# A change to a kernel

A Trainium2 kernel in raw Bass. Each change is traced through the code before it is run; then its result is given, and at the end why.

## The inputs

From the reference program:

~~~python
kernel_name = 'mk_prb_d1_jaxref_r8_6be1d0'
_drawn_inputs = setup_inputs
def setup_inputs(seed: int=0):
    np.random.seed(seed)
    _w = jnp.asarray
    def _L0_attn_setup():
        import jax, jax.numpy as jnp
        import numpy as np
        import math
        HIDDEN = 128
        HEADS = 16
        HEAD_DIM = HIDDEN // HEADS
        B, S = (2, 256)
        def _xavier(key, shape):
            fan_in, fan_out = (shape[1], shape[0])
            limit = math.sqrt(6.0 / (fan_in + fan_out))
            return jax.random.uniform(key, shape, jnp.float32, -limit, limit)
        key = jax.random.key(seed)
        ks = jax.random.split(key, 5)
        x = jax.random.normal(ks[0], (B, S, HIDDEN), jnp.float32)
        Wq = _xavier(ks[1], (HIDDEN, HIDDEN))
        Wk = _xavier(ks[2], (HIDDEN, HIDDEN))
        Wv = _xavier(ks[3], (HIDDEN, HIDDEN))
        Wo = _xavier(ks[4], (HIDDEN, HIDDEN))
        bq = jnp.zeros((HIDDEN,), jnp.float32)
        bk = jnp.zeros((HIDDEN,), jnp.float32)
        bv = jnp.zeros((HIDDEN,), jnp.float32)
        bo = jnp.zeros((HIDDEN,), jnp.float32)
        return {'x': x, 'Wq': Wq, 'bq': bq, 'Wk': Wk, 'bk': bk, 'Wv': Wv, 'bv': bv, 'Wo': Wo, 'bo': bo}
    _L0_attn_in = _L0_attn_setup()
    def _L0_ffn_setup():
        import jax, jax.numpy as jnp
        import numpy as np
        key = jax.random.key(seed)
        k1, k2, k3 = jax.random.split(key, 3)
        B, T, D, E = (4, 256, 128, 8)
        x = jax.random.normal(k1, (B, T, D), dtype=jnp.float32)
        gate_w = jax.random.normal(k2, (E, D), dtype=jnp.float32) * (1.0 / np.sqrt(D))
        bound = float(np.sqrt(6.0 / (D + D)))
        We = jax.random.uniform(k3, (E, D, D), dtype=jnp.float32, minval=-bound, maxval=bound)
        return {'x': x, 'gate_w': gate_w, 'We': We}
    _L0_ffn_in = _L0_ffn_setup()
    _d = {'L0_attn_x': _L0_attn_in['x'], 'L0_attn_Wq': _L0_attn_in['Wq'], 'L0_attn_bq': _L0_attn_in['bq'], 'L0_attn_Wk': _L0_attn_in['Wk'], 'L0_attn_bk': _L0_attn_in['bk'], 'L0_attn_Wv': _L0_attn_in['Wv'], 'L0_attn_bv': _L0_attn_in['bv'], 'L0_attn_Wo': _L0_attn_in['Wo'], 'L0_attn_bo': _L0_attn_in['bo'], 'L0_ffn_gate_w': _L0_ffn_in['gate_w'], 'L0_ffn_We': _L0_ffn_in['We']}
    _x0 = _d['L0_attn_x']
    _d['L0_attn_x'] = jax.random.normal(jax.random.fold_in(jax.random.key(seed), 1), (32, 256, 128), dtype=_x0.dtype)
    del _x0
    return _d
def setup_inputs(seed=0):
    import zlib
    import numpy as np
    out = dict(_drawn_inputs(seed))
    spreads = {'L0_attn_bq': (0.0, 0.582),
     'L0_attn_bk': (0.0, 0.8),
     'L0_attn_bv': (0.0, 0.1),
     'L0_attn_bo': (0.0, 0.1)}
    factors = {}
    for name, (base, spread) in spreads.items():
        noise = np.random.default_rng([zlib.crc32(name.encode()), seed]).standard_normal(out[name].shape)
        drawn = base * np.exp(spread * noise) if base else spread * noise
        out[name] = jnp.asarray(drawn.astype(out[name].dtype))
    for name, factor in factors.items():
        out[name] = (out[name] * factor).astype(out[name].dtype)
    return out
~~~

## The kernel

This version passes the check below. Parts that the changes do not touch are left out, as marked.

~~~python
from contextlib import ExitStack
import concourse.bass as bass
from concourse import mybir
FP32 = mybir.dt.float32
BF16 = mybir.dt.bfloat16
FP32R = mybir.dt.float32r
U32 = mybir.dt.uint32
ALU = mybir.AluOpType
ACT = mybir.ActivationFunctionType
AX = mybir.AxisListType
NSEQ, S, D = 32, 256, 128
H, HD = 16, 8
E = 8
P = 128
QT = S // P
NB = 4
PRE, NXT = 2, 3
PARTS = 3
PART_ROWS = PARTS * HD
MAX_PARTS = 2
MAX_ROW = PARTS * PART_ROWS
ZERO_ROWS = HD
MASK_ROW = MAX_ROW + ZERO_ROWS
STEPS = 3
MASK_ROWS = -(-P // STEPS)
ALL_ROWS = MASK_ROW + MASK_ROWS
HALF = P // 2
HG = 4
NG = H // HG
ITEMS = 3 * NG
LAG = 4
VW = 32
VGRP = 2
OW = HD + 1
VG = D + E
EH = 4
SCALE = float(HD) ** -0.5
EPS = 1e-5
TINY, MASKED, FIRST_STEP = -23, 27, 64
A_STEPS = [2.0 ** (FIRST_STEP - i * (MASKED - TINY)) for i in range(STEPS)]
B_STEPS = [-(2.0 ** (MASKED - FIRST_STEP + i * (MASKED - TINY))) for i in range(STEPS)]
HIGH_BITS = 0xFFFFF000
GAP, TOTAL, GATES, SHARE, WEIGHT = range(1, 6)
SUM_Q0, SUM_Q1, PAIRS, FOURS, RESULT = range(1, 6)
def head(grp, c):
    return (grp // VGRP) * VGRP * HG + c * VGRP + grp % VGRP
def stand_alone(eng, passed):
    eng.sem_inc(passed, 1)
class Seq:
    def __init__(self, i, c):
        self.i, self.c = i, c
    def __add__(self, k):
        return Seq(self.i, self.c + k)
    @property
    def n(self):
        return self.i * NB + self.c
    @property
    def buf(self):
        return self.c % NB
    @property
    def turn(self):
        return self.i + self.c // NB
    @property
    def none(self):
        return isinstance(self.i, int) and self.n < 0
def upto(seq, per=1, k=None, unit=1):
    return 0 if seq.none else (seq.n * per + (per if k is None else k)) * unit
def bass_block(nc, x, wq, wk, bq, bk, wv, bv, wo, bo, gate, we, out):
    ctx = ExitStack()
    with ctx:
        def sb(name, shape, dt=FP32):
            return ctx.enter_context(nc.sbuf_tensor(name, shape, dt))
        def sbs(name, shape, dt=FP32, n=NB):
            return [sb(f"{name}{b}", shape, dt) for b in range(n)]
        def pb(name):
            return ctx.enter_context(nc.psum_tensor(name, [P, 512], FP32))
        def sem(name):
            return ctx.enter_context(nc.semaphore(name))
        def sems(*names):
            return [sem(n) for n in names]
# ... lines 81 to 83 left out
        we_hl = sb("we_hl", [P, 2, E, D], FP32R)
        wvg_sb = sb("wvg_sb", [P, VG])
        wo_sb = sb("wo_sb", [P, D])
        we_sb = sb("we_sb", [P, E, D])
        bv_sb = sb("bv_sb", [P, 1])
        bv_wide = sb("bv_wide", [P, P])
        bias_out = sb("bias_out", [P, D])
        ident = sb("ident", [P, P])
        q_steps = sb("q_steps", [P, P], BF16)
        k_steps = sb("k_steps", [P, P], BF16)
# ... lines 94 to 101 left out
        qstack = sbs("qstack", [P, H, S], BF16)
        kstack = sbs("kstack", [P, H, S], BF16)
# ... lines 104 to 113 left out
        w_high = sb("w_high", [P, E, D])
        parts = sb("parts", [P, 2, PARTS, S], BF16)
        rest = sb("rest", [P, 2, S])
# ... lines 117 to 139 left out
        scoreT_ps = [pb(f"scoreT_ps{b}") for b in range(2)]
        oT_ps = pb("oT_ps")
        m0, m1, m2 = pb("m0"), pb("m1"), pb("m2")
        moe_ps = [m1, m2]
        scratch = [nc.dram_tensor(f"scratch{b}", [3 * PARTS, P, S], BF16, kind="Internal").ap() for b in range(NB)]
        ld_qk, ld_bqk, ld_w, ld_we, ld_bias, pool_const, dve_const, pe_bias, dve_bias = sems(
            "ld_qk", "ld_bqk", "ld_w", "ld_we", "ld_bias", "pool_const", "dve_const", "pe_bias", "dve_bias")
        dve_stack, pool_fill, pool_zero, dve_zero, dve_weights, act_weights = sems(
            "dve_stack", "pool_fill", "pool_zero", "dve_zero", "dve_weights", "act_weights")
        dma_fill = {b: sem(f"dma_fill{b}") for b in range(PRE, NB)}
        dma_first = sem("dma_first")
        pool_steps, ld_zero = sems("pool_steps", "ld_zero")
        dma_x = sems(*(f"dma_x{b}" for b in range(NB)))
        dma_scratch_q, dma_scratch_k = sems("dma_scratch_q", "dma_scratch_k")
        dma_stack = sems(*(f"dma_stack{b}" for b in range(NB)))
        dma_max, dma_out = sems("dma_max", "dma_out")
        dve_stats, dve_mv, pool_eps, pool_rstd, xn_done = sems("dve_stats", "dve_mv", "pool_eps", "pool_rstd", "xn_done")
        pe_xnT, act_xnT, dve_halves, act_high, pool_xb = sems("pe_xnT", "act_xnT", "dve_halves", "act_high", "pool_xb")
        pe_qk, act_part1, dve_rest, act_part2, pool_part3 = sems("pe_qk", "act_part1", "dve_rest", "act_part2", "pool_part3")
        pe_score, dve_max, pe_mT, act_mT, dve_mT = sems("pe_score", "dve_max", "pe_mT", "act_mT", "dve_mT")
        pe_vg, act_v, dve_top, dve_index, dve_hit, act_gate, dve_total, pool_gate = sems(
            "pe_vg", "act_v", "dve_top", "dve_index", "dve_hit", "act_gate", "dve_total", "pool_gate")
        pe_scoreT, act_exp, pe_pv, act_oT = sems("pe_scoreT", "act_exp", "pe_pv", "act_oT")
        pe_moe, dve_lower, act_upper, pool_sum = sems("pe_moe", "dve_lower", "act_upper", "pool_sum")
        pe_o, dve_den, dve_o, pe_oTn, act_oTn, pe_y, dve_out = sems(
            "pe_o", "dve_den", "dve_o", "pe_oTn", "act_oTn", "pe_y", "dve_out")
        dve_passed, pe_passed, sp_passed, pool_passed = sems("dve_passed", "pe_passed", "sp_passed", "pool_passed")
        NSTACK = 6
        NQK, NW, CONSTS = 2, 4, 8
        x_t = x.rearrange("(s q p) d -> s p q d", q=QT, p=P)
        out_t = out.rearrange("(s q p) d -> s p q d", q=QT, p=P)
        def over_slots(slot):
            for s in range(NSEQ + 2):
                slot(Seq(0, s), s)
        def has(s, k):
            return 0 <= s + k < NSEQ
        def behind(t, s, n):
            k = -1 if n >= LAG else -2
            return (t + k, (n - LAG) % ITEMS) if has(s, k) else (None, None)
        block = ctx.enter_context(nc.Block())
        @block.sync
        def _(sp):
            sp.dma_start(x_sb[0][:], x_t[0]).then_inc(dma_x[0], 16)
            sp.dma_start(wqk_sb[:, 0, :], wq).then_inc(ld_qk, 16)
            sp.dma_start(wqk_sb[:, 1, :], wk).then_inc(ld_qk, 16)
            sp.dma_start(x_sb[1][:], x_t[1]).then_inc(dma_x[1], 16)
            sp.dma_start(bqk_sb[:, 0:1], bq.unsqueeze(1)).then_inc(ld_bqk, 16)
            sp.dma_start(bqk_sb[:, 1:2], bk.unsqueeze(1)).then_inc(ld_bqk, 16)
            sp.wait_ge(pool_const, 1)
            for b in range(NB):
# ... lines 190 to 194 left out
            sp.dma_start(wvg_sb[:, D:VG], gate).then_inc(ld_w, 16)
            sp.dma_start(bias_out[:], bo.unsqueeze(0).to_broadcast([P, D])).then_inc(ld_bias, 16)
            sp.dma_start(we_sb[:], we.rearrange("e d m -> d e m")).then_inc(ld_we, 16)
            sp.dma_start(x_sb[3][:], x_t[3]).then_inc(dma_x[3], 16)
            def store(fin):
                sp.wait_ge(dve_out, upto(fin))
                sp.dma_start(out_t[fin.n], out_sb[:]).then_inc(dma_out, 16)
            def stacks(pre, s):
                last = pre + (-NB)
                scr = scratch[pre.buf]
                sp.wait_ge(act_part1, upto(pre))
                sp.wait_ge(act_part2, upto(pre, per=2))
                sp.dma_start(scr[2 * PARTS + 1:].rearrange("a r t -> r a t"), parts[:, 1, 0:PARTS - 1]).then_inc(dma_scratch_k, 16)
                sp.wait_ge(pool_part3, upto(pre, per=2, k=1))
                sp.dma_start(scr[0:PARTS].rearrange("a r t -> r a t"), parts[:, 0]).then_inc(dma_scratch_q, 16)
                sp.wait_ge(pool_part3, upto(pre, per=2))
                sp.dma_start(scr[PARTS + 1:2 * PARTS + 1].rearrange("a r t -> r a t"), parts[:, 1]).then_inc(dma_scratch_k, 16)
                sp.wait_ge(pe_scoreT, upto(last, per=ITEMS))
                sp.wait_ge(pe_score, upto(last, per=ITEMS))
                stand_alone(sp, sp_passed)
                if s < 0:
                    sp.wait_ge(dve_stack, 2 * (s + PRE + 1))
                    sp.wait_ge(ld_zero, 16 * NB)
                rows = scr.rearrange("a (d h) t -> (a d) h t", h=H)
                qs, ks = qstack[pre.buf], kstack[pre.buf]
                def load(heads, sem):
                    sp.wait_ge(dma_scratch_q, upto(pre, unit=16))
                    for r in range(PARTS):
                        n = PART_ROWS + (ZERO_ROWS if r == PARTS - 1 else 0)
                        sp.dma_start(qs[r * PART_ROWS:r * PART_ROWS + n, heads], rows[0:n, heads]).then_inc(sem, 16)
                    sp.wait_ge(dma_scratch_k, upto(pre, per=2, unit=16))
                    for r in range(PARTS):
                        turned = PART_ROWS + ZERO_ROWS + r * HD
                        sp.dma_start(ks[r * PART_ROWS:(r + 1) * PART_ROWS, heads],
                                     rows[turned:turned + PART_ROWS, heads]).then_inc(sem, 16)
                if s == -PRE:
                    load(slice(0, H // 2), dma_first)
                    load(slice(H // 2, H), dma_stack[pre.buf])
                else:
                    load(slice(0, H), dma_stack[pre.buf])
            def slot(t, s):
                if has(s, -3):
                    store(t + (-3))
                if has(s, -1):
                    m = t + (-1)
                    sp.wait_ge(dve_mT, upto(m))
                    for part in range(MAX_PARTS):
                        sp.dma_start(qstack[m.buf][MAX_ROW + part:MAX_ROW + part + 1], mT[:, part]).then_inc(dma_max, 16)
                if has(s, NB):
                    new = t + NB
                    sp.wait_ge(xn_done, upto(t))
                    sp.wait_ge(pool_xb, upto(t))
                    sp.dma_start(x_sb[new.buf][:], x_t[new.n]).then_inc(dma_x[new.buf], 16)
                if has(s, PRE):
                    stacks(t + PRE, s)
            for s in range(-PRE, 0):
                stacks(Seq(0, s + PRE), s)
            for b in range(PRE, NB):
                sp.dma_start(qstack[b][MASK_ROW:ALL_ROWS], qstack[0][MASK_ROW:ALL_ROWS]).then_inc(dma_fill[b], 16)
                sp.dma_start(kstack[b][MAX_ROW:ALL_ROWS], kstack[0][MAX_ROW:ALL_ROWS]).then_inc(dma_fill[b], 16)
            over_slots(slot)
            store(Seq(0, NSEQ - 1))
            sp.wait_ge(dma_out, upto(Seq(0, NSEQ - 1), unit=16))
        @block.gpsimd
        def _(pool):
            g = nc.gpsimd
            def spread(nxt):
                pool.wait_ge(dve_mv, upto(nxt))
                stand_alone(pool, pool_passed)
                g.tensor_scalar(var_eps[:], mv[:, :, 1], 1.0, EPS, ALU.mult, ALU.add).then_inc(pool_eps, 1)
                pool.wait_ge(pool_eps, upto(nxt))
                pool.wait_ge(xn_done, upto(nxt + (-1)))
                stand_alone(pool, pool_passed)
                g.tensor_tensor(rstd[:], var_eps[:], minus_half[:], ALU.pow).then_inc(pool_rstd, 1)
# ... lines 269 to 273 left out
                for q in range(QT):
                    ins = g.tensor_scalar(xn[:, q, :], x_sb[nxt.buf][:, q, :], mv[:, q, 0:1], rstd[:, q:q + 1],
                                          ALU.subtract, ALU.mult)
                ins.then_inc(xn_done, 1)
            def part3(pre):
                for c in range(2):
                    pool.wait_ge(act_part2, upto(pre, per=2, k=c + 1))
                    pool.wait_ge(dma_scratch_q, upto(pre + (-1), unit=16))
                    pool.wait_ge(dma_scratch_k, upto(pre + (-1), per=2, unit=16))
                    g.tensor_tensor(parts[:, c, 2, :], rest[:, c, :], parts[:, c, 1, :], ALU.subtract).then_inc(pool_part3, 1)
            def mask_step(i):
                g.affine_select(out=k_steps[:], in_=k_steps[:], compare_op=ALU.is_gt, fill=B_STEPS[i],
                                base=1 + i - STEPS * MASK_ROW, pattern=[[-1, P]], channel_multiplier=STEPS).then_inc(pool_steps, 1)
                pool.wait_ge(pool_steps, 2 * i + 1)
                g.affine_select(out=q_steps[:], in_=q_steps[:], compare_op=ALU.not_equal, fill=A_STEPS[i],
                                base=STEPS * MASK_ROW - i, pattern=[[1, P]], channel_multiplier=-STEPS).then_inc(pool_steps, 1)
                pool.wait_ge(pool_steps, 2 * i + 2)
            def fill_vaug(b):
                g.memset(vaug[b][:], 0.0).then_inc(pool_zero, 1)
                pool.wait_ge(pool_zero, 1 + b)
                vv = vaug[b][:].rearrange("p q h c -> p (q h c)")
                ins = g.memset(bass.AP(tensor=vv.tensor, offset=vv.offset + HD,
                                       ap=[list(vv.ap[0]), [VGRP * VW, QT * H // VGRP], [VW + OW, VGRP]]), 1.0)
                ins.then_inc(pool_fill, 1)
            def sum_tile(m, q):
                pool.wait_ge(dve_lower, upto(m, per=2, k=q + 1))
                pool.wait_ge(act_upper, upto(m, per=2, k=q + 1))
                g.tensor_tensor(fours[:, :, q, :], lower[:, :, q, :], upper[:, :, q, :], ALU.add).then_inc(pool_sum, 1)
            def gates(t, k):
                if k == GAP:
# ... lines 304 to 317 left out
                if k == WEIGHT:
                    pool.wait_ge(pool_gate, upto(t, per=WEIGHT, k=SHARE))
                    pool.wait_ge(dve_lower, upto(t + (-NB), per=2))
                    pool.wait_ge(act_upper, upto(t + (-NB), per=2))
                    ins = g.tensor_tensor(weight[t.buf][:], share[:, :, 0], share[:, :, 1], ALU.add)
                ins.then_inc(pool_gate, 1)
            def slot(t, s):
                fin = t + (-2)
                for n in range(ITEMS):
                    if n == 0 and has(s, 0):
                        pool.wait_ge(dma_x[t.buf], 16 * (t.turn + 1))
                        if s == 0:
                            pool.wait_ge(dve_bias, 1)
                        g.tensor_tensor(xb[t.buf][:], x_sb[t.buf][:],
                                        bias_out[:].unsqueeze(1).to_broadcast([P, QT, D]), ALU.add).then_inc(pool_xb, 1)
                    if n == 0 and has(s, -2):
                        sum_tile(fin, 1)
                    if n == 1 and has(s, -2):
                        pool.wait_ge(pool_sum, upto(fin, per=RESULT, k=SUM_Q1))
                        g.tensor_tensor(pairs[:], fours[:, 0:2], fours[:, 2:4], ALU.add).then_inc(pool_sum, 1)
                    if n == 2 and has(s, 0):
                        gates(t, GAP)
                    if n == 3 and has(s, -2):
                        pool.wait_ge(pool_sum, upto(fin, per=RESULT, k=PAIRS))
                        g.tensor_tensor(mixed[:], pairs[:, 0], pairs[:, 1], ALU.add).then_inc(pool_sum, 1)
                    if n == 4 and has(s, PRE):
                        part3(t + PRE)
                    if n == 5 and has(s, -2):
                        pool.wait_ge(pool_sum, upto(fin, per=RESULT, k=FOURS))
                        pool.wait_ge(pool_xb, upto(fin))
                        pool.wait_ge(dve_out, upto(fin + (-1)))
                        g.tensor_tensor(res[:], mixed[:], xb[fin.buf][:], ALU.add).then_inc(pool_sum, 1)
                    if n == 5 and has(s, 0):
                        gates(t, TOTAL)
                    if n == 5 and has(s, NXT):
                        normalise(t + NXT)
                    if n == 7 and has(s, 0):
                        gates(t, GATES)
                        gates(t, SHARE)
                        gates(t, WEIGHT)
                    if n == 7 and has(s, -1):
                        sum_tile(t + (-1), 0)
# ... lines 360 to 366 left out
            g.iota(expert_no[:], pattern=[[1, E]], base=0, channel_multiplier=0).then_inc(pool_const, 1)
            g.memset(q_steps[:], 0.0).then_inc(pool_const, 1)
            g.memset(k_steps[:], 0.0).then_inc(pool_const, 1)
            pool.wait_ge(pool_const, CONSTS)
            mask_step(0)
            mask_step(1)
            spread(Seq(0, 0))
            mask_step(2)
            g.affine_select(out=k_steps[:], in_=k_steps[:], compare_op=ALU.is_ge, fill=1.0,
                            base=-MASK_ROW, pattern=[[0, P]], channel_multiplier=1).then_inc(pool_steps, 1)
            fill_vaug(0)
            spread(Seq(0, 1))
            fill_vaug(1)
            part3(Seq(0, 0))
            spread(Seq(0, 2))
            fill_vaug(2)
            part3(Seq(0, 1))
            fill_vaug(3)
            over_slots(slot)
        @block.scalar
        def _(act):
            a = nc.scalar
            def take_exp(f, k):
                grp, j = k // 3, k % 3
                pr = probs[grp]
                act.wait_ge(pe_scoreT, upto(f, per=ITEMS, k=k + 1))
                if j == 0:
                    act.wait_ge(pe_pv, upto(f + (-1), per=NG, k=grp + 1))
                if j < 2:
                    o = pr[:, 0:3:2, 2 * j:2 * j + 2, :].rearrange("p b h c -> p h b c")
# ... lines 397 to 401 left out
            def take_values(t, s):
                act.wait_ge(pe_vg, upto(t))
                act.wait_ge(dve_index, upto(t + (-1)))
                a.copy(logits[:], m1[:, 0:QT * VG].rearrange("p (q c) -> p q c", q=QT)[:, :, D:VG])
                act.wait_ge(pe_pv, upto(t + (-NB), per=NG))
                if s < NB:
                    act.wait_ge(pool_fill, 1 + s)
                for q in range(QT):
                    v = vaug[t.buf][:, q].rearrange("p h c -> p (h c)")
# ... lines 411 to 415 left out
            def part1(pre):
                act.wait_ge(pe_qk, upto(pre))
                act.wait_ge(dma_scratch_q, upto(pre + (-1), unit=16))
                act.wait_ge(dma_scratch_k, upto(pre + (-1), per=2, unit=16))
                for c in range(2):
                    ins = a.activation(parts[:, c, 0, :], m2[:, c * S:(c + 1) * S], ACT.Identity, bias=bqk_sb[:, c:c + 1])
                ins.then_inc(act_part1, 1)
            def part2(pre):
                for c in range(2):
                    act.wait_ge(dve_rest, upto(pre, per=2, k=c + 1))
                    a.copy(parts[:, c, 1, :], rest[:, c, :]).then_inc(act_part2, 1)
            def copy_input(nxt):
                act.wait_ge(pe_xnT, upto(nxt))
                a.copy(xnT[nxt.buf][:], m1[:, 0:S]).then_inc(act_xnT, 1)
            def round_input(nxt):
                act.wait_ge(dve_halves, upto(nxt, per=2, k=1))
                act.wait_ge(pe_moe, upto(nxt + (-NB), per=4))
                a.copy(xnT_hl[nxt.buf][:, 0], xnT_high[:]).then_inc(act_high, 1)
# ... lines 434 to 441 left out
            def slot(t, s):
                mix, fin = t + (-1), t + (-2)
                for n in range(ITEMS):
                    if n == 1 and has(s, 0):
                        take_values(t, s)
                    if n == 1 and has(s, -1):
                        act.wait_ge(pe_mT, upto(mix))
                        act.wait_ge(dma_max, upto(mix + (-1), per=MAX_PARTS, unit=16))
                        a.copy(mT[:, 0], m0[0:H, 0:S]).then_inc(act_mT, 1)
                    if n == 2 and has(s, PRE):
                        part1(t + PRE)
                    if n == 6 and has(s, -2):
                        act.wait_ge(pe_pv, upto(fin, per=NG))
                        act.wait_ge(pe_o, upto(fin + (-1)))
                        a.copy(oT[:].rearrange("p r t -> p (r t)"), oT_ps[:]).then_inc(act_oT, 1)
                    if n == 11 and has(s, NXT):
                        copy_input(t + NXT)
                    if n == 11 and has(s, -1):
                        upper_experts(mix, 1)
                    if n == 11 and has(s, NXT):
                        round_input(t + NXT)
                    f, k = behind(t, s, n)
                    if f:
                        take_exp(f, k)
                    if n == 3 and has(s, PRE):
                        part2(t + PRE)
                    if n == 3 and has(s, 0):
                        act.wait_ge(pool_gate, upto(t, per=WEIGHT, k=GAP))
                        act.wait_ge(pool_gate, upto(t + (-1), per=WEIGHT, k=GATES))
                        a.activation(numer[:, :, 1], gap[:], ACT.Exp).then_inc(act_gate, 1)
                    if n == 5 and has(s, -1):
                        upper_experts(mix, 0)
                    if n == 10 and has(s, -2):
                        act.wait_ge(pe_oTn, upto(fin))
                        act.wait_ge(pe_y, upto(fin + (-1)))
                        a.copy(oTn[:], m0[:, 0:S]).then_inc(act_oTn, 1)
            act.wait_ge(pool_const, 2)
            a.activation(table_load[:], minus_half[:], ACT.Exp)
            act.wait_ge(dve_weights, 1)
            a.copy(wqk_hl[:, 0], w_high[:, 0:2]).then_inc(act_weights, 1)
            for k in range(NXT):
                round_input(Seq(0, k))
                act.wait_ge(dve_halves, upto(Seq(0, k), per=2))
                copy_input(Seq(0, k))
                if k == 0:
                    act.wait_ge(ld_bqk, 16 * 2)
                if k < PRE:
                    part1(Seq(0, k))
                    part2(Seq(0, k))
            act.wait_ge(dve_weights, 3)
            a.copy(we_hl[:, 0], w_high[:]).then_inc(act_weights, 1)
            over_slots(slot)
        @block.vector
        def _(dve):
            v = nc.vector
            def take_max(t, n):
                dve.wait_ge(pe_score, upto(t, per=ITEMS, k=n + 1))
                grp, j = n // 3, n % 3
                if j == 0:
                    o, w = negmax[t.buf][:, 0, head(grp, 0):head(grp, HG - 1) + 1:VGRP], HG
                else:
# ... lines 503 to 506 left out
            def best_experts(t):
                dve.wait_ge(act_v, upto(t))
                dve.wait_ge(pool_gate, upto(t + (-1), per=WEIGHT, k=GAP))
                stand_alone(dve, dve_passed)
                for q in range(QT):
                    ins = v.max(top[:, q, :], logits[:, q, :])
                ins.then_inc(dve_top, 1)
            def best_numbers(t):
                dve.wait_ge(dve_top, upto(t))
                dve.wait_ge(dve_hit, upto(t + (-1)))
                stand_alone(dve, dve_passed)
                for q in range(QT):
                    ins = v.max_index(topi[:, q, :], top[:, q, :], logits[:, q, :])
                ins.then_inc(dve_index, 1)
            def hits(t):
                dve.wait_ge(dve_index, upto(t))
                dve.wait_ge(pool_gate, upto(t + (-1), per=WEIGHT, k=SHARE))
                v.tensor_tensor(hit[:], expert_no[:].unsqueeze(1).unsqueeze(1).to_broadcast([P, QT, 2, E]),
                                topi[:, :, 0:2].unsqueeze(3).to_broadcast([P, QT, 2, E]), ALU.is_equal).then_inc(dve_hit, 1)
            def total(t):
                dve.wait_ge(pool_gate, upto(t, per=WEIGHT, k=TOTAL))
                v.reciprocal(rtotal[:], egap1[:]).then_inc(dve_total, 1)
            def lower_experts(m, q):
                dve.wait_ge(pe_moe, upto(m, per=4, k=2 * q + 1))
                dve.wait_ge(pool_gate, upto(m, per=WEIGHT))
                dve.wait_ge(pool_sum, upto(m + (-1), per=RESULT, k=q + 1))
                v.tensor_tensor(lower[:, :, q, :], m1[:].rearrange("p (e m) -> p e m", e=EH),
                                weight[m.buf][:, q, 0:EH].unsqueeze(2).to_broadcast([P, EH, D]),
                                ALU.mult).then_inc(dve_lower, 1)
            def outputs(first, width):
                o = m0[:, first:QT * S]
                return bass.AP(tensor=o.tensor, offset=o.offset,
                               ap=[list(o.ap[0]), [VW, QT * H // VGRP], [OW, VGRP], [1, width]])
            def high_half(full, high):
                return v.tensor_scalar(high.bitcast(U32), full.bitcast(U32), HIGH_BITS, None, ALU.bitwise_and)
            def low_half(full, high, low):
                return v.tensor_tensor(low, full, high, ALU.subtract)
            def halve_input(nxt, s):
                if s < 0:
                    dve.wait_ge(pe_xnT, upto(nxt))
                else:
                    dve.wait_ge(act_xnT, upto(nxt))
                dve.wait_ge(act_high, upto(nxt + (-1)))
                high_half(m1[:, 0:S], xnT_high[:]).then_inc(dve_halves, 1)
                dve.wait_ge(dve_halves, upto(nxt, per=2, k=1))
                dve.wait_ge(pe_moe, upto(nxt + (-NB), per=4))
                low_half(m1[:, 0:S], xnT_high[:], xnT_hl[nxt.buf][:, 1]).then_inc(dve_halves, 1)
            def measure(nxt):
                dve.wait_ge(dma_x[nxt.buf], 16 * (nxt.turn + 1))
                dve.wait_ge(dve_mv, upto(nxt + (-1)))
                stand_alone(dve, dve_passed)
                for q in range(QT):
                    ins = v.bn_stats(stats[:, q, :], x_sb[nxt.buf][:, q, :])
                ins.then_inc(dve_stats, 1)
            def moments(nxt):
                dve.wait_ge(dve_stats, upto(nxt))
                dve.wait_ge(xn_done, upto(nxt + (-1)))
                stand_alone(dve, dve_passed)
                for q in range(QT):
                    ins = v.bn_aggr(mv[:, q, :], stats[:, q, :])
                ins.then_inc(dve_mv, 1)
            def take_rest(pre):
                dve.wait_ge(act_part1, upto(pre))
                dve.wait_ge(pool_part3, upto(pre + (-1), per=2))
                for c in range(2):
                    v.scalar_tensor_tensor(rest[:, c, :], m2[:, c * S:(c + 1) * S], bqk_sb[:, c:c + 1],
                                           parts[:, c, 0, :], ALU.add, ALU.subtract).then_inc(dve_rest, 1)
            def slot(t, s):
                mix, fin = t + (-1), t + (-2)
                for n in range(ITEMS):
                    if has(s, 0):
                        take_max(t, n)
                    if n == 1 and has(s, NXT):
                        measure(t + NXT)
                    if n == 1 and has(s, -1):
                        dve.wait_ge(act_mT, upto(mix))
                        v.tensor_tensor(mT[:, 1], m0[0:H, 0:S], mT[:, 0], ALU.subtract).then_inc(dve_mT, 1)
                    if n == 2 and has(s, NXT):
                        moments(t + NXT)
                    if n == 2 and has(s, 0):
                        best_experts(t)
                    if n == 2 and has(s, PRE):
                        take_rest(t + PRE)
                    if n == 4 and has(s, 0):
                        best_numbers(t)
                    if n == 5 and has(s, 0):
                        hits(t)
                    if n == 6 and has(s, -1):
                        lower_experts(mix, 0)
                    if n == 6 and has(s, 0):
                        total(t)
                    if n == 8 and has(s, -2):
                        dve.wait_ge(pe_o, upto(fin))
                        ins = v.reciprocal(rden[:].rearrange("p q (c j) -> p (q c) j", j=VGRP), outputs(HD, 1)[:, :, :, 0])
                        ins.then_inc(dve_den, 1)
                    if n == 9 and has(s, -2):
                        dve.wait_ge(dve_den, upto(fin))
                        dve.wait_ge(pe_oTn, upto(fin + (-1)))
                        ins = v.tensor_tensor(o_sb[:].rearrange("p q (c j d) -> p (q c) j d", j=VGRP, d=HD), outputs(0, HD),
                                              rden[:].rearrange("p q (c j) -> p (q c) j", j=VGRP).unsqueeze(3).to_broadcast(
                                                  [P, QT * H // VGRP, VGRP, HD]), ALU.mult)
                        ins.then_inc(dve_o, 1)
                    if n == 9 and has(s, -1):
                        lower_experts(mix, 1)
                    if n == 11 and has(s, NXT):
                        halve_input(t + NXT, s)
                    if n == 11 and has(s, -2):
                        dve.wait_ge(pe_y, upto(fin))
                        dve.wait_ge(pool_sum, upto(fin, per=RESULT))
                        dve.wait_ge(dma_out, upto(fin + (-1), unit=16))
                        v.tensor_tensor(out_sb[:].rearrange("p q d -> p (q d)"), m0[:, 0:S],
                                        res[:].rearrange("p q d -> p (q d)"), ALU.add).then_inc(dve_out, 1)
            def first_normalised(nxt):
                dve.wait_ge(pool_rstd, upto(nxt))
                dve.wait_ge(pe_xnT, upto(nxt + (-1)))
                stand_alone(dve, dve_passed)
                for q in range(QT):
                    ins = v.tensor_scalar(xn[:, q, :], x_sb[nxt.buf][:, q, :], mv[:, q, 0:1], rstd[:, q:q + 1],
                                          ALU.subtract, ALU.mult)
                ins.then_inc(xn_done, 1)
            def fill_stack(stack, steps):
                v.tensor_copy(stack[HALF:P].rearrange("p h (q t) -> p (h q) t", q=QT),
                              steps[HALF:P].unsqueeze(1).to_broadcast([HALF, H * QT, P])).then_inc(dve_stack, 1)
            v.memset(bv_wide[:], 0.0).then_inc(dve_zero, 1)
            measure(Seq(0, 0))
            moments(Seq(0, 0))
            dve.wait_ge(ld_qk, 16 * NQK)
            high_half(wqk_sb[:], w_high[:, 0:2]).then_inc(dve_weights, 1)
            dve.wait_ge(dve_weights, 1)
            low_half(wqk_sb[:], w_high[:, 0:2], wqk_hl[:, 1]).then_inc(dve_weights, 1)
            first_normalised(Seq(0, 0))
            measure(Seq(0, 1))
            moments(Seq(0, 1))
            halve_input(Seq(0, 0), -3)
            dve.wait_ge(pool_const, CONSTS)
            dve.wait_ge(pool_steps, 2 * STEPS + 1)
            fill_stack(qstack[0], q_steps)
            first_normalised(Seq(0, 1))
            fill_stack(kstack[0], k_steps)
            dve.wait_ge(ld_bqk, 16 * 2)
            take_rest(Seq(0, 0))
            measure(Seq(0, 2))
            moments(Seq(0, 2))
            halve_input(Seq(0, 1), -2)
            dve.wait_ge(ld_w, 16 * NW)
            dve.wait_ge(dve_zero, 1)
            v.tensor_scalar(bv_wide[:], bv_wide[:], bv_sb[:], None, ALU.add).then_inc(dve_const, 1)
            first_normalised(Seq(0, 2))
            take_rest(Seq(0, 1))
            fill_stack(qstack[1], q_steps)
            fill_stack(kstack[1], k_steps)
            halve_input(Seq(0, 2), -1)
            dve.wait_ge(pe_bias, 1)
            dve.wait_ge(ld_bias, 16)
            v.tensor_tensor(bias_out[:], bias_out[:], m0[:, 0:D], ALU.add).then_inc(dve_bias, 1)
            dve.wait_ge(ld_we, 16)
            dve.wait_ge(act_weights, 1)
            high_half(we_sb[:], w_high[:]).then_inc(dve_weights, 1)
            dve.wait_ge(dve_weights, 3)
            low_half(we_sb[:], w_high[:], we_hl[:, 1]).then_inc(dve_weights, 1)
            over_slots(slot)
        @block.tensor
        def _(pe):
            tn = nc.tensor
            def by_halves(o, high, low, other_high, other_low):
                for first, l, r in ((True, high, other_high), (False, high, other_low), (False, low, other_high)):
                    ins = tn.matmul(o, l, r, start=first, stop=l is low)
                return ins
            def score_item(t, s, n):
                grp, j = n // 3, n % 3
                if n >= 2:
                    pe.wait_ge(dve_max, upto(t, per=ITEMS, k=n - 1))
                else:
                    pe.wait_ge(dve_max, upto(t + (-1), per=ITEMS, k=ITEMS + n - 1))
                if n == 0 and s == 0:
                    pe.wait_ge(dma_first, 16 * NSTACK)
                if n == (ITEMS // 2 if s == 0 else 0):
                    pe.wait_ge(dma_stack[t.buf], 16 * NSTACK * (t.turn + 1))
                if n == 0 and PRE <= s < NB:
                    pe.wait_ge(dma_fill[t.buf], 16 * 2)
                ps = score_ps[n % 2][:]
                qs, ks = qstack[t.buf], kstack[t.buf]
                if j == 0:
                    for c in range(HG):
                        h = head(grp, c)
                        ins = tn.matmul(ps[:, c * P:(c + 1) * P], qs[0:ALL_ROWS, h, 0:P], ks[0:ALL_ROWS, h, 0:P],
                                        start=True, stop=True)
                else:
                    for c in range(2):
                        h = head(grp, 2 * (j - 1) + c)
                        for q, top in ((0, MAX_ROW), (1, ALL_ROWS)):
                            ins = tn.matmul(ps[:, c * S + q * P:c * S + (q + 1) * P], qs[0:top, h, P:S],
                                            ks[0:top, h, q * P:(q + 1) * P], start=True, stop=True)
                ins.then_inc(pe_score, 1)
            def scoreT_item(f, n):
# ... lines 702 to 706 left out
                if n == 0:
                    pe.wait_ge(dma_max, upto(f, per=MAX_PARTS, unit=16))
                ps = scoreT_ps[n % 2][:]
                qs, ks = qstack[f.buf], kstack[f.buf]
# ... lines 711 to 738 left out
            def experts(m, d):
                q, up = d // 2, d % 2
                cols = slice(q * P, (q + 1) * P)
                by_halves(moe_ps[up][:], xnT_hl[m.buf][:, 0, cols], xnT_hl[m.buf][:, 1, cols],
                          *(we_hl[:, a, EH * up:EH * (up + 1), :].rearrange("p e m -> p (e m)") for a in range(2))
                          ).then_inc(pe_moe, 1)
            def turn_input(nxt):
                pe.wait_ge(xn_done, upto(nxt))
                for q in range(QT):
                    ins = tn.transpose(m1[:, q * P:(q + 1) * P], xn[:, q, :], ident[:])
                ins.then_inc(pe_xnT, 1)
            def project(pre):
                pe.wait_ge(dve_rest, upto(pre + (-1), per=2))
                pe.wait_ge(dve_halves, upto(pre, per=2))
                pe.wait_ge(act_high, upto(pre))
                for c in range(2):
                    ins = by_halves(m2[:, c * S:(c + 1) * S], wqk_hl[:, 0, c], wqk_hl[:, 1, c],
                                    xnT_hl[pre.buf][:, 0], xnT_hl[pre.buf][:, 1])
                ins.then_inc(pe_qk, 1)
            def slot(t, s):
                pre, mix, fin = t + PRE, t + (-1), t + (-2)
                for n in range(ITEMS):
                    f, k = behind(t, s, n)
                    if has(s, 0):
                        score_item(t, s, n)
                    if n == 1 and has(s, 0):
                        if has(s, PRE):
                            pe.wait_ge(dve_halves, upto(pre, per=2))
                        else:
                            pe.wait_ge(dve_lower, upto(fin, per=2))
                        for q in range(QT):
                            ins = tn.matmul(m1[:, q * VG:(q + 1) * VG], xnT[t.buf][:, q * P:(q + 1) * P], wvg_sb[:],
                                            start=True, stop=True)
                        ins.then_inc(pe_vg, 1)
                    if n == 1 and has(s, -1):
                        pe.wait_ge(dve_max, upto(mix, per=ITEMS))
                        if s == 1:
                            pe.wait_ge(dve_bias, 1)
                        pe.wait_ge(dve_out, upto(fin + (-1)))
                        for q in range(QT):
# ... lines 779 to 790 left out
                    if n == 4 and has(s, -1):
                        if s == 1:
                            pe.wait_ge(dve_weights, 4)
                            pe.wait_ge(act_weights, 2)
                        if has(s, 0):
                            pe.wait_ge(act_v, upto(t))
# ... lines 797 to 799 left out
                        if has(s, PRE):
                            pe.wait_ge(dve_rest, upto(pre, per=2))
                        else:
                            pe.wait_ge(act_upper, upto(fin, per=2))
# ... lines 804 to 842 left out
            pe.wait_ge(pool_const, 5)
            turn_input(Seq(0, 0))
            pe.wait_ge(dve_weights, 2)
            pe.wait_ge(act_weights, 1)
            project(Seq(0, 0))
            pe.wait_ge(act_xnT, 1)
            pe.wait_ge(dve_halves, 2)
            turn_input(Seq(0, 1))
            project(Seq(0, 1))
            pe.wait_ge(ld_w, 16 * NW)
            pe.wait_ge(dve_const, 1)
            tn.matmul(m0[:, 0:D], bv_wide[:], wo_sb[:], start=True, stop=True).then_inc(pe_bias, 1)
            pe.wait_ge(act_xnT, 2)
            pe.wait_ge(dve_halves, 4)
            turn_input(Seq(0, 2))
            pe.wait_ge(act_xnT, 3)
            over_slots(slot)
def kernel(L0_attn_x, L0_attn_Wq, L0_attn_bq, L0_attn_Wk, L0_attn_bk, L0_attn_Wv, L0_attn_bv,
           L0_attn_Wo, L0_attn_bo, L0_ffn_gate_w, L0_ffn_We):
    import numpy as np
    import concourse.bacc as bacc
    from concourse.bass_utils import run_bass_kernel_spmd
    def by_feature(w):
        w = np.asarray(w)
        return np.swapaxes(w.reshape((H, HD) + w.shape[1:]), 0, 1).reshape(w.shape)
    host = {
        "x": np.asarray(L0_attn_x).reshape(NSEQ * S, D),
        "wq": by_feature(L0_attn_Wq).T, "wk": by_feature(L0_attn_Wk).T,
        "bq": by_feature(L0_attn_bq), "bk": by_feature(L0_attn_bk),
        "wv": np.asarray(L0_attn_Wv).T, "bv": np.asarray(L0_attn_bv),
        "wo": np.asarray(L0_attn_Wo).T, "bo": np.asarray(L0_attn_bo),
        "gate": np.asarray(L0_ffn_gate_w).T, "we": np.asarray(L0_ffn_We),
    }
    nc = bacc.Bacc("TRN2", target_bir_lowering=False, num_devices=1)
    arrays, args = {}, {}
    for name, a in host.items():
        arrays[f"in_{name}"] = np.ascontiguousarray(a)
        args[name] = nc.dram_tensor(f"in_{name}", a.shape, FP32, kind="ExternalInput").ap()
    out = nc.dram_tensor("out", (NSEQ * S, D), FP32, kind="ExternalOutput").ap()
    bass_block(nc, out=out, **args)
    r = run_bass_kernel_spmd(nc, [arrays], core_ids=[0])
    return r.results[0]["out"].reshape(NSEQ, S, D)
~~~

## The check

Each version is built for the chip and then run in the instruction-level simulator with its race detector on. The run must end, and the outputs must be finite and agree with the reference within bounds. A version can fail by a data race, a semaphore race, a deadlock, NaN or inf, wrong values, a read of memory that it has not written, or a refusal by the build. The simulator fills memory that was never written with NaN and refuses most reads of bytes that still belong to an earlier tile.

## Change 1, to the kernel above

~~~diff
--- before.py
+++ after.py
@@ -146,7 +146,6 @@
             "ld_qk", "ld_bqk", "ld_w", "ld_we", "ld_bias", "pool_const", "dve_const", "pe_bias", "dve_bias")
         dve_stack, pool_fill, pool_zero, dve_zero, dve_weights, act_weights = sems(
             "dve_stack", "pool_fill", "pool_zero", "dve_zero", "dve_weights", "act_weights")
-        dma_fill = {b: sem(f"dma_fill{b}") for b in range(PRE, NB)}
         dma_first = sem("dma_first")
         pool_steps, ld_zero = sems("pool_steps", "ld_zero")
         dma_x = sems(*(f"dma_x{b}" for b in range(NB)))
@@ -155,7 +154,7 @@
         dma_max, dma_out = sems("dma_max", "dma_out")
         dve_stats, dve_mv, pool_eps, pool_rstd, xn_done = sems("dve_stats", "dve_mv", "pool_eps", "pool_rstd", "xn_done")
         pe_xnT, act_xnT, dve_halves, act_high, pool_xb = sems("pe_xnT", "act_xnT", "dve_halves", "act_high", "pool_xb")
-        pe_qk, act_part1, dve_rest, act_part2, pool_part3 = sems("pe_qk", "act_part1", "dve_rest", "act_part2", "pool_part3")
+        pe_qk, act_part1, dve_rest, act_part2, part3_done = sems("pe_qk", "act_part1", "dve_rest", "act_part2", "part3_done")
         pe_score, dve_max, pe_mT, act_mT, dve_mT = sems("pe_score", "dve_max", "pe_mT", "act_mT", "dve_mT")
         pe_vg, act_v, dve_top, dve_index, dve_hit, act_gate, dve_total, pool_gate = sems(
             "pe_vg", "act_v", "dve_top", "dve_index", "dve_hit", "act_gate", "dve_total", "pool_gate")
@@ -168,9 +167,11 @@
         NQK, NW, CONSTS = 2, 4, 8
         x_t = x.rearrange("(s q p) d -> s p q d", q=QT, p=P)
         out_t = out.rearrange("(s q p) d -> s p q d", q=QT, p=P)
-        def over_slots(slot):
+        def over_slots(slot, between=None):
             for s in range(NSEQ + 2):
                 slot(Seq(0, s), s)
+                if between:
+                    between(s)
         def has(s, k):
             return 0 <= s + k < NSEQ
         def behind(t, s, n):
@@ -205,14 +206,14 @@
                 sp.wait_ge(act_part1, upto(pre))
                 sp.wait_ge(act_part2, upto(pre, per=2))
                 sp.dma_start(scr[2 * PARTS + 1:].rearrange("a r t -> r a t"), parts[:, 1, 0:PARTS - 1]).then_inc(dma_scratch_k, 16)
-                sp.wait_ge(pool_part3, upto(pre, per=2, k=1))
+                sp.wait_ge(part3_done, upto(pre, per=2, k=1))
                 sp.dma_start(scr[0:PARTS].rearrange("a r t -> r a t"), parts[:, 0]).then_inc(dma_scratch_q, 16)
-                sp.wait_ge(pool_part3, upto(pre, per=2))
+                sp.wait_ge(part3_done, upto(pre, per=2))
                 sp.dma_start(scr[PARTS + 1:2 * PARTS + 1].rearrange("a r t -> r a t"), parts[:, 1]).then_inc(dma_scratch_k, 16)
                 sp.wait_ge(pe_scoreT, upto(last, per=ITEMS))
                 sp.wait_ge(pe_score, upto(last, per=ITEMS))
                 stand_alone(sp, sp_passed)
-                if s < 0:
+                if s + PRE < NB:
                     sp.wait_ge(dve_stack, 2 * (s + PRE + 1))
                     sp.wait_ge(ld_zero, 16 * NB)
                 rows = scr.rearrange("a (d h) t -> (a d) h t", h=H)
@@ -249,9 +250,6 @@
                     stacks(t + PRE, s)
             for s in range(-PRE, 0):
                 stacks(Seq(0, s + PRE), s)
-            for b in range(PRE, NB):
-                sp.dma_start(qstack[b][MASK_ROW:ALL_ROWS], qstack[0][MASK_ROW:ALL_ROWS]).then_inc(dma_fill[b], 16)
-                sp.dma_start(kstack[b][MAX_ROW:ALL_ROWS], kstack[0][MAX_ROW:ALL_ROWS]).then_inc(dma_fill[b], 16)
             over_slots(slot)
             store(Seq(0, NSEQ - 1))
             sp.wait_ge(dma_out, upto(Seq(0, NSEQ - 1), unit=16))
@@ -280,7 +278,7 @@
                     pool.wait_ge(act_part2, upto(pre, per=2, k=c + 1))
                     pool.wait_ge(dma_scratch_q, upto(pre + (-1), unit=16))
                     pool.wait_ge(dma_scratch_k, upto(pre + (-1), per=2, unit=16))
-                    g.tensor_tensor(parts[:, c, 2, :], rest[:, c, :], parts[:, c, 1, :], ALU.subtract).then_inc(pool_part3, 1)
+                    g.tensor_tensor(parts[:, c, 2, :], rest[:, c, :], parts[:, c, 1, :], ALU.subtract).then_inc(part3_done, 1)
             def mask_step(i):
                 g.affine_select(out=k_steps[:], in_=k_steps[:], compare_op=ALU.is_gt, fill=B_STEPS[i],
                                 base=1 + i - STEPS * MASK_ROW, pattern=[[-1, P]], channel_multiplier=STEPS).then_inc(pool_steps, 1)
@@ -377,10 +375,8 @@
             fill_vaug(0)
             spread(Seq(0, 1))
             fill_vaug(1)
-            part3(Seq(0, 0))
             spread(Seq(0, 2))
             fill_vaug(2)
-            part3(Seq(0, 1))
             fill_vaug(3)
             over_slots(slot)
         @block.scalar
@@ -488,9 +484,11 @@
                 if k < PRE:
                     part1(Seq(0, k))
                     part2(Seq(0, k))
-            act.wait_ge(dve_weights, 3)
-            a.copy(we_hl[:, 0], w_high[:]).then_inc(act_weights, 1)
-            over_slots(slot)
+            def between(s):
+                if s == 0:
+                    act.wait_ge(dve_weights, 3)
+                    a.copy(we_hl[:, 0], w_high[:]).then_inc(act_weights, 1)
+            over_slots(slot, between)
         @block.vector
         def _(dve):
             v = nc.vector
@@ -567,7 +565,7 @@
                 ins.then_inc(dve_mv, 1)
             def take_rest(pre):
                 dve.wait_ge(act_part1, upto(pre))
-                dve.wait_ge(pool_part3, upto(pre + (-1), per=2))
+                dve.wait_ge(part3_done, upto(pre + (-1), per=2))
                 for c in range(2):
                     v.scalar_tensor_tensor(rest[:, c, :], m2[:, c * S:(c + 1) * S], bqk_sb[:, c:c + 1],
                                            parts[:, c, 0, :], ALU.add, ALU.subtract).then_inc(dve_rest, 1)
@@ -624,9 +622,19 @@
                     ins = v.tensor_scalar(xn[:, q, :], x_sb[nxt.buf][:, q, :], mv[:, q, 0:1], rstd[:, q:q + 1],
                                           ALU.subtract, ALU.mult)
                 ins.then_inc(xn_done, 1)
+            def first_part3(pre):
+                for c in range(2):
+                    dve.wait_ge(act_part2, upto(pre, per=2, k=c + 1))
+                    dve.wait_ge(dma_scratch_q, upto(pre + (-1), unit=16))
+                    dve.wait_ge(dma_scratch_k, upto(pre + (-1), per=2, unit=16))
+                    stand_alone(dve, dve_passed)
+                    v.tensor_tensor(parts[:, c, 2, :], rest[:, c, :], parts[:, c, 1, :], ALU.subtract).then_inc(part3_done, 1)
             def fill_stack(stack, steps):
                 v.tensor_copy(stack[HALF:P].rearrange("p h (q t) -> p (h q) t", q=QT),
                               steps[HALF:P].unsqueeze(1).to_broadcast([HALF, H * QT, P])).then_inc(dve_stack, 1)
+            def fill_stacks(b):
+                fill_stack(qstack[b], q_steps)
+                fill_stack(kstack[b], k_steps)
             v.memset(bv_wide[:], 0.0).then_inc(dve_zero, 1)
             measure(Seq(0, 0))
             moments(Seq(0, 0))
@@ -638,33 +646,37 @@
             measure(Seq(0, 1))
             moments(Seq(0, 1))
             halve_input(Seq(0, 0), -3)
+            first_normalised(Seq(0, 1))
+            measure(Seq(0, 2))
+            moments(Seq(0, 2))
+            dve.wait_ge(ld_bqk, 16 * 2)
+            take_rest(Seq(0, 0))
+            first_part3(Seq(0, 0))
+            halve_input(Seq(0, 1), -2)
             dve.wait_ge(pool_const, CONSTS)
             dve.wait_ge(pool_steps, 2 * STEPS + 1)
-            fill_stack(qstack[0], q_steps)
-            first_normalised(Seq(0, 1))
-            fill_stack(kstack[0], k_steps)
-            dve.wait_ge(ld_bqk, 16 * 2)
-            take_rest(Seq(0, 0))
-            measure(Seq(0, 2))
-            moments(Seq(0, 2))
-            halve_input(Seq(0, 1), -2)
+            fill_stacks(0)
+            first_normalised(Seq(0, 2))
+            take_rest(Seq(0, 1))
+            first_part3(Seq(0, 1))
+            halve_input(Seq(0, 2), -1)
             dve.wait_ge(ld_w, 16 * NW)
             dve.wait_ge(dve_zero, 1)
             v.tensor_scalar(bv_wide[:], bv_wide[:], bv_sb[:], None, ALU.add).then_inc(dve_const, 1)
-            first_normalised(Seq(0, 2))
-            take_rest(Seq(0, 1))
-            fill_stack(qstack[1], q_steps)
-            fill_stack(kstack[1], k_steps)
-            halve_input(Seq(0, 2), -1)
-            dve.wait_ge(pe_bias, 1)
-            dve.wait_ge(ld_bias, 16)
-            v.tensor_tensor(bias_out[:], bias_out[:], m0[:, 0:D], ALU.add).then_inc(dve_bias, 1)
-            dve.wait_ge(ld_we, 16)
-            dve.wait_ge(act_weights, 1)
-            high_half(we_sb[:], w_high[:]).then_inc(dve_weights, 1)
-            dve.wait_ge(dve_weights, 3)
-            low_half(we_sb[:], w_high[:], we_hl[:, 1]).then_inc(dve_weights, 1)
-            over_slots(slot)
+            fill_stacks(1)
+            def between(s):
+                if s == 0:
+                    dve.wait_ge(pe_bias, 1)
+                    dve.wait_ge(ld_bias, 16)
+                    v.tensor_tensor(bias_out[:], bias_out[:], m0[:, 0:D], ALU.add).then_inc(dve_bias, 1)
+                    dve.wait_ge(ld_we, 16)
+                    dve.wait_ge(act_weights, 1)
+                    high_half(we_sb[:], w_high[:]).then_inc(dve_weights, 1)
+                    dve.wait_ge(dve_weights, 3)
+                    low_half(we_sb[:], w_high[:], we_hl[:, 1]).then_inc(dve_weights, 1)
+                if s < PRE:
+                    fill_stacks(s + PRE)
+            over_slots(slot, between)
         @block.tensor
         def _(pe):
             tn = nc.tensor
@@ -682,8 +694,6 @@
                     pe.wait_ge(dma_first, 16 * NSTACK)
                 if n == (ITEMS // 2 if s == 0 else 0):
                     pe.wait_ge(dma_stack[t.buf], 16 * NSTACK * (t.turn + 1))
-                if n == 0 and PRE <= s < NB:
-                    pe.wait_ge(dma_fill[t.buf], 16 * 2)
                 ps = score_ps[n % 2][:]
                 qs, ks = qstack[t.buf], kstack[t.buf]
                 if j == 0:
@@ -762,6 +772,8 @@
                     if has(s, 0):
                         score_item(t, s, n)
                     if n == 1 and has(s, 0):
+                        if s == 0:
+                            pe.wait_ge(act_xnT, NXT)
                         if has(s, PRE):
                             pe.wait_ge(dve_halves, upto(pre, per=2))
                         else:
@@ -849,13 +861,12 @@
             pe.wait_ge(dve_halves, 2)
             turn_input(Seq(0, 1))
             project(Seq(0, 1))
+            pe.wait_ge(act_xnT, 2)
+            pe.wait_ge(dve_halves, 4)
+            turn_input(Seq(0, 2))
             pe.wait_ge(ld_w, 16 * NW)
             pe.wait_ge(dve_const, 1)
             tn.matmul(m0[:, 0:D], bv_wide[:], wo_sb[:], start=True, stop=True).then_inc(pe_bias, 1)
-            pe.wait_ge(act_xnT, 2)
-            pe.wait_ge(dve_halves, 4)
-            turn_input(Seq(0, 2))
-            pe.wait_ge(act_xnT, 3)
             over_slots(slot)
 def kernel(L0_attn_x, L0_attn_Wq, L0_attn_bq, L0_attn_Wk, L0_attn_bk, L0_attn_Wv, L0_attn_bv,
            L0_attn_Wo, L0_attn_bo, L0_ffn_gate_w, L0_ffn_We):
~~~

### Trace

**Step 1. The diff in order.**
- `dma_fill` semaphores are removed.
- `pool_part3` becomes `part3_done`.
- `over_slots` gains `between`, called after `slot(Seq(0, s), s)`.
- SP `stacks`: the waits are renamed, and `dve_stack`/`ld_zero` are awaited for `s + PRE < NB`.
- SP loses the fill DMAs into `qstack[2..3]` and `kstack[2..3]`.
- Pool: the increment is renamed, and the prologue calls `part3(Seq(0, 0))` and `part3(Seq(0, 1))` go.
- ACT: the high copy of `w_high` into `we_hl` moves to `between(0)`.
- DVE: `take_rest` wait renamed; `first_part3` and `fill_stacks` are added; the prologue is reordered.
- DVE: the `bias_out` add, the `we_sb` halving and stacks 2 and 3 move into `between`.
- PE: the `dma_fill` wait goes, `act_xnT` is awaited at slot 0, n=1, and `turn_input(Seq(0, 2))` comes before the bias matmul into `m0`.

**Step 2. Names.** `pool_part3` was used in two SP waits, the Pool increment and one DVE wait, and all four are renamed. The two printed uses of `dma_fill` are both removed. The left-out lines of `scoreT_item` cannot be checked for either name.

**Step 3. Part 3 on DVE.** Does `first_part3(0)` read `rest` before it is written? `take_rest(0)` raises `dve_rest` to 2. ACT `part2(0)` waits `dve_rest` at 1 and 2, then raises `act_part2`, and `first_part3` waits on `act_part2` at 1 and 2. The read of `rest` and of `parts[:, c, 1]` is therefore ordered through ACT. For pre=1 it waits `dma_scratch_q` at 16 and `dma_scratch_k` at 32, so the DMAs of sequence 0 have left `parts`. Both operands are in SBUF, legal for VectorE.

The count of `part3_done` is 2 per sequence: DVE makes 1..4, then Pool makes 5 and 6 in slot 0 for sequence 2. Pool's first waits there are `act_part2` at 5, `dma_scratch_q` at 32 and `dma_scratch_k` at 64. SP issues those stores for sequence 1 only after `part3_done` reaches 4. The two incrementing engines are ordered.

**Step 4. Does the new prologue finish?**
- `first_normalised(1)` needs `pool_rstd` 2 and `pe_xnT` 1. Pool reaches `spread(Seq(0, 1))` with `dve_mv` 2, which `moments(Seq(0, 1))` gives earlier.
- `moments(2)` waits `xn_done` 2, just given by `first_normalised(1)`. That increment is also behind Pool's read of `mv` for sequence 1.
- `take_rest(0)` needs `act_part1` 1, hence `pe_qk` 1, hence `dve_halves` 2, given by the earlier `halve_input(0)`.
- `halve_input(1)` needs `pe_xnT` 2, which PE gives from `xn_done` 2.
- `first_normalised(2)` needs `pool_rstd` 3 and `pe_xnT` 2. Pool no longer waits for `part3` there.
- `take_rest(1)` needs `act_part1` 2. ACT `part1(1)` waits for sequence 0's scratch stores, and SP issues these before its `dve_stack` wait.
- `halve_input(2)` waits `pe_xnT` 3. PE does `turn_input(2)` after `act_xnT` 2 and `dve_halves` 4, both already due.

The prologue drains on all printed lines. PE's bias matmul waits `dve_const` 1, which DVE gives before `fill_stacks(1)`.

**Step 5. Stacks 2 and 3.** SP awaits `dve_stack` 2, 4, 6, 8 for s = -2, -1, 0, 1. `fill_stacks(0..3)` produce exactly 8 increments. With the fill before the row loads, `q_steps` values reach rows 64..127 and the DMAs then overwrite the lower ones. SP's wait for 6 in slot 0 depends on DVE leaving slot 0. DVE's slot 0 works on sequence 0 scores, `x_sb[3]` and `parts` of sequence 2, and needs no stack 2 load, so this wait by itself makes no cycle.

**Step 6. The moved bias.** Who still waits for `dve_bias`? PE waits only at `s == 1`. Pool, unchanged, does this at n=0 of slot 0:
`if s == 0: pool.wait_ge(dve_bias, 1)`
The only printed increment is `v.tensor_tensor(bias_out[:], ...).then_inc(dve_bias, 1)`, now inside DVE's `between(0)`. `over_slots` runs `slot(Seq(0, 0), 0)` to its end first. So Pool's n=0 needs DVE to complete all twelve items of slot 0. Does DVE's slot 0 need Pool's slot 0?

**Step 7. DVE slot 0 by hand.**
- n=1: `measure(3)` waits `dma_x[3]` 16, issued in SP's prologue.
- n=2: `moments(3)` waits `xn_done` 3, met. `best_experts(0)` waits `pool_gate` at `upto(Seq(0, -1), ...)` = 0, met.
- n=2: `take_rest(2)` waits `part3_done` 4, met by DVE itself.
- n=4 and n=5: `best_numbers` has no Pool wait, and `hits` has only a previous-sequence one, which is 0.
- n=6: `total(0)` waits `pool_gate` at `upto(t, per=WEIGHT, k=TOTAL)` = 0*5 + 2 = 2.

`pool_gate` rises only in `gates`, through `ins.then_inc(pool_gate, 1)`. Pool calls `gates(t, GAP)` at n=2 and `gates(t, TOTAL)` at n=5, both after its n=0 wait. Pool's instruction stream runs in order, so neither call is reached.

The cycle is: Pool at slot 0 n=0 waits `dve_bias` 1; DVE reaches that increment only after `total(0)`; `total(0)` waits `pool_gate` 2; Pool gives that only after n=0. No timing avoids it.

**Step 8. Could an unseen line break the cycle?** The left-out Pool lines are inside `normalise`, inside `gates`, and at the end of `slot` with the start of the prologue. The left-out DVE lines are inside `take_max`. They cannot be read. The printed `gates(t, GAP)` and `gates(t, TOTAL)` calls supply the count of 2 for sequence 0, with per-sequence totals of exactly five, which leaves no room for extra increments.

**Step 9. The others.** ACT also stops, at slot 0 n=3 on `pool_gate` 1. DVE halts at n=6, so PE halts some items later on `dve_max`. The moved `we_hl` copy waits `dve_weights` 3 after ACT's slot 0, and its consumer on PE is in slot 1, so it adds nothing before the stop. The `act_xnT` wait of 3 at PE n=1 is met by ACT's prologue.

**Step 10. Weighing.** The prologue accesses traced are ordered, and no race was found before the stop. The circular wait between Pool and DVE in slot 0 is certain on every schedule. The forecast is a deadlock, met in the first slot.

Verdict before the run: it deadlocks (chance of passing: 3 in 100).

### Result

The version deadlocked.

~~~text
DeadlockException: Deadlock detected!
simulate(): machine quiescent with 36 timeline(s) still parked — deadlock:
  core 0 I-121: parked on SemWait { wait: SyncWait { sync_type: semaphore, id: 139, ant_name: Some("pool_xb"), wait_mode: sem_ge_imm, wait_value: Some(1), wait_reg: None }, receive_overhead_ns: 0 }
  core 0 I-2623: parked on SemWait { wait: SyncWait { sync_type: semaphore, id: 157, ant_name: Some("pool_gate"), wait_mode: sem_ge_imm, wait_value: Some(1), wait_reg: None }, receive_overhead_ns: 4 }
  core 0 I-5097: parked on SemWait { wait: SyncWait { sync_type: semaphore, id: 157, ant_name: Some("pool_gate"), wait_mode: sem_ge_imm, wait_value: Some(2), wait_reg: None }, receive_overhead_ns: 7 }
  core 0 I-7608: parked on SemWait { wait: SyncWait { sync_type: semaphore, id: 146, ant_name: Some("dve_max"), wait_mode: sem_ge_imm, wait_value: Some(8), wait_reg: None }, receive_overhead_ns: 29 }
[cut]
~~~

## Trying a fix

Steps 6 and 7 found this: I-5097, parked on `pool_gate` 2, is DVE's `total(0)`, ahead of the increment Pool needs. I-121 is SP awaiting `pool_xb` 1; Pool's own line is cut. `dve_bias` must rise before DVE enters `over_slots`.

~~~diff
--- before.py
+++ after.py
@@ -665,9 +665,9 @@
             v.tensor_scalar(bv_wide[:], bv_wide[:], bv_sb[:], None, ALU.add).then_inc(dve_const, 1)
             fill_stacks(1)
+            dve.wait_ge(pe_bias, 1)
+            dve.wait_ge(ld_bias, 16)
+            v.tensor_tensor(bias_out[:], bias_out[:], m0[:, 0:D], ALU.add).then_inc(dve_bias, 1)
             def between(s):
                 if s == 0:
-                    dve.wait_ge(pe_bias, 1)
-                    dve.wait_ge(ld_bias, 16)
-                    v.tensor_tensor(bias_out[:], bias_out[:], m0[:, 0:D], ALU.add).then_inc(dve_bias, 1)
                     dve.wait_ge(ld_we, 16)
                     dve.wait_ge(act_weights, 1)
~~~

PE raises `pe_bias` in its prologue from `dve_const` 1, given before `fill_stacks(1)`, so the moved add finishes and Pool passes its first item. The weight halving and stacks 2 and 3 stay in `between`; SP issues the scratch stores and input load before its `dve_stack` waits at 6 and 8, so those close no cycle. Counts are unchanged. The remaining risk is a race in the reordered prologue or a left-out line, which the deadlock may have hidden. Chance of passing: 88 in 100.

The patched version passed the check.

The run confirms the repair in the simulator only; the patched version was not run on a chip. The try's sentence that `dve_bias` must rise before DVE enters `over_slots` is too strict: it has to rise before DVE's wait in `total(0)`, and the patch's place is one that meets this. The patch cures the fault and adds no wait. It gives up deferring the `bias_out` add past DVE's slot 0, the line at fault. The weight halving and stacks 2 and 3 stay in `between`. `first_part3`, the reordered prologue and the new `act_xnT` wait passed together; none was tested alone.

## Why change 1 failed

The deciding rule comes from the code: each engine runs its stream in order, so an increment behind a wait that itself depends on that increment never arrives. Before the change DVE made the `bias_out` add before `over_slots`, with its inputs supplied from the PE and SP prologues, so Pool's first item needed nothing from DVE's slot 0. A chip would hang too (not run): no timing can satisfy either wait.

The trace in hindsight. The forecast was right. Steps 6 and 7 decided it, and their pairing of the two waits holds.

Step 2 is false: "The two printed uses of `dma_fill`". Besides the definition there are three: two SP increments and one PE wait.

Step 3 is false: "SP issues those stores for sequence 1 only after `part3_done` reaches 4". Only the last store waits for 4; the q store waits for 3, and the first k store waits only on ACT. `dma_scratch_k` at 64 includes that last store, so its conclusion holds.

Step 8 infers around left-out lines; the parked `pool_gate` waits support it. The patched version settles the doubts about `first_part3`, `fill_stacks` and the removed `dma_fill` for the simulator only.

To carry over. When a one-time increment moves from before a loop to after its first trip, find every engine that waits for it in that trip, and check whether the moving engine's own first trip needs, directly or through another engine, anything those engines give afterwards.
